# A change to a kernel

A Trainium2 kernel in raw Bass. Each change is traced through the code before it is run; then its result is given, and at the end why.

## The inputs

From the reference program:

~~~python
kernel_name = 'mk_flamingo_gated_d2_seqx_r4_995c9c'
~~~

The reference program's inputs, by name, type and shape:

~~~text
x: float32 [8, 256, 512]
ctx_2048: float32 [8, 256, 512]
g_xattn: float32 [2]
g_ffn: float32 [2]
L0_xattn_ssm_kernel: float32 [32, 512]
L0_xattn_D: float32 [32]
L0_ffn_w1: float32 [2048, 512]
L0_ffn_b1: float32 [2048]
L0_ffn_w2: float32 [512, 2048]
L0_ffn_b2: float32 [512]
L1_xattn_theta_w: float32 [128, 256]
L1_xattn_theta_b: float32 [128]
L1_xattn_phi_w: float32 [128, 256]
L1_xattn_phi_b: float32 [128]
L1_xattn_g_w: float32 [128, 256]
L1_xattn_g_b: float32 [128]
L1_xattn_ln_gamma: float32 [128, 512]
L1_xattn_ln_beta: float32 [128, 512]
L1_xattn_out_w: float32 [256, 128]
L1_xattn_out_b: float32 [256]
L1_ffn_w1: float32 [2048, 512]
L1_ffn_g1: float32 [512]
L1_ffn_w2: float32 [2048, 512]
L1_ffn_g2: float32 [512]
L1_ffn_w3: float32 [512, 2048]
L1_ffn_g3: float32 [2048]
~~~

## The kernel

This version passes the check below. Parts that the changes do not touch are left out, as marked.

~~~python
from contextlib import ExitStack, contextmanager
import concourse.bass as bass
from concourse import mybir
F32 = mybir.dt.float32
BF16 = mybir.dt.bfloat16
I16 = mybir.dt.int16
ALU = mybir.AluOpType
ACT = mybir.ActivationFunctionType
AX = mybir.AxisListType.X
RED = bass.bass_isa.ReduceOp
ds = bass.ds
P = 128
# ... lines 13 to 20 left out
    def done(self, ins):
        ins.then_inc(self.sem, 1)
        self.k += 1
    def wait(self):
        self.eng.wait_ge(self.sem, self.base + self.k)
    @contextmanager
    def loop(self, times, per):
        outer, before = self.base, self.k
# ... lines 29 to 33 left out
def flamingo_gated_block(nc, x_d, ctx_d, g_xattn_d, g_ffn_d, ssm_d, D_d, fw1_d, fb1_d, fw2_d, fb2_d,
                         theta_w_d, theta_b_d, phi_w_d, phi_b_d, g_w_d, g_b_d, gamma_d, beta_d,
                         out_w_d, out_b_d, bw1_d, bg1_d, bw2_d, bg2_d, bw3_d, bg3_d, out_d):
    NB, DM, L = x_d.shape
    HEADS = ssm_d.shape[0]
    HD = DM // HEADS
    FF = fw1_d.shape[0]
# ... lines 41 to 43 left out
    FT = FF // P
# ... lines 45 to 49 left out
    PAIRS = HD * 4 + HD // 2
# ... lines 51 to 56 left out
    with ExitStack() as ctx:
# ... lines 58 to 63 left out
        def cut(kib, words, dt=F32):
            a = arena[:, int(kib * KB):int(kib * KB) + words]
            return a if dt == F32 else a.bitcast(dt)
        turn = sb("turn", [P, 16 * KB])
        x_res = cut(0, NT * L).rearrange("p (t l) -> p t l", t=NT)
        ctxT = cut(32, ROWS * DM).rearrange("p (r c) -> p r c", r=ROWS)
        xn1 = cut(32, NT * L).rearrange("p (t l) -> p t l", t=NT)
        qT = cut(64, ROWS * DM).rearrange("p (r c) -> p r c", r=ROWS)
        ctx_nat = cut(96, NT * L).rearrange("p (t l) -> p t l", t=NT)
        raw = [cut(160, 2048), cut(168, 2048), cut(112, 2048), cut(120, 2048)]
        kv = cut(96, 2 * LB * NB * PAIRS).rearrange("p (s b n) -> p s b n", s=2, b=LB)
        at = 96 + 2 * LB * NB * PAIRS * 4 / 1024
        cdup = cut(at, 2 * ROWS * 12).rearrange("p (s r i) -> p s r i", s=2, r=ROWS)
        at += 2 * ROWS * 12 * 4 / 1024
        qdup = cut(at, 2 * ROWS * 16).rearrange("p (s r i) -> p s r i", s=2, r=ROWS)
        at += 2 * ROWS * 16 * 4 / 1024
        assert at <= 130
        hid = cut(0, NG * FT * L).rearrange("p (q f n) -> p q f n", q=NG, f=FT)
        order2 = [(q + 2) % NG for q in range(NG)]
        gated = cut(96, P)
        junk1 = cut(98, G * L).rearrange("p (j l) -> p j l", j=G)
        tmp1 = cut(98, NT * L * 3 // 8).rearrange("p (j l) -> p j l", l=L)
        xqT = cut(128, 4096, BF16).rearrange("p (k n) -> p k n", k=LB)
        fw1T = cut(144, 4096, BF16).rearrange("p (k f) -> p k f", k=LB)
        fw2T = cut(160, 4096, BF16).rearrange("p (f o) -> p f o", f=FT)
        hq = cut(128, 8192, BF16).rearrange("p (s f n) -> p s f n", s=2, f=FT)
        ctx3 = cut(32, NT * L).rearrange("p (t l) -> p t l", t=NT)
# ... lines 91 to 96 stand in the diff
        gx = cut(80, 2 * L).rearrange("p (s b l) -> p s b l", s=2, b=4)
        prob = cut(84, 2 * 4 * L).rearrange("p (s b t) -> p s b t", s=2, b=4)
        probT = cut(100, 4 * L).rearrange("p (b t) -> p b t", b=4)
        hln = [cut(108, L), cut(110, L), cut(160, L)]
        sil = cut(32, 4 * L).rearrange("p (c n) -> p c n", c=4)
        junk = cut(40, 2048)
        xg = cut(48, 2 * L).rearrange("p (j n) -> p j n", j=2)
        xq4T = cut(52, 2 * 512, BF16).rearrange("p (s k n) -> p s k n", s=2, k=8)
        qi4 = turn[:, 3072:3584].bitcast(I16)
        qb4 = turn[:, 3584:4096].bitcast(BF16)
        hh = cut(64, 2 * 2048).rearrange("p (s n) -> p s n", s=2)
        hg = cut(80, 2 * 2048).rearrange("p (s n) -> p s n", s=2)
        hqi = cut(96, 1024, I16)
        hqb = cut(100, 1024, BF16)
        hqT = cut(104, 1024, BF16).rearrange("p (f n) -> p f n", f=FT)
        g12 = cut(164, 2 * L).rearrange("p (j n) -> p j n", j=2)
        g3 = cut(168, 2048)
        wqi = turn[:, 0:2048].bitcast(I16).rearrange("p (s n) -> p s n", s=2)
        wqb = turn[:, 2048:4096].bitcast(BF16).rearrange("p (s n) -> p s n", s=2)
        x0 = turn[:, 0:4 * L].rearrange("p (s l) -> p s l", s=4)
        toep = cut(130, 4 * L).rearrange("p (s l) -> p s l", s=4)
        prod, half = [[m.rearrange("p (r n) -> p r n", r=ROWS) for m in (turn[:, a:a + ROWS * 32], turn[:, a + 1024:a + 1024 + ROWS * 32])]
                      for a in (0, 2048)]
        w2i = turn[:, 2048:3072].bitcast(I16)
        w2b = turn[:, 3072:4096].bitcast(BF16)
        hqi2 = turn[:, 0:2048].bitcast(I16).rearrange("p (s n) -> p s n", s=2)
# ... lines 123 to 138 left out
        sw2 = sb("sw2", [P, LB])
        iw2 = sb("iw2", [P, LB])
        sw2b = sb("sw2b", [P, L])
        diag = sw2b.rearrange("p (c n) -> p c n", c=LB)
        b2b = sb("b2b", [P, L])
        bn2 = sb("bn2", [P, 2, G, 6])
        mv2 = sb("mv2", [P, 2, G, 2])
        ve = sb("ve", [P, G])
        rstd2 = sb("rstd2", [P, 2, G])
        bn, mv, rstd = bn2[:, 0], mv2[:, 0], rstd2[:, 0]
        nmean = sb("nmean", [P, G])
        shift2 = sb("shift2", [P, 2, G])
        neg1 = sb("neg1", [P, G])
        row_sum = sb("row_sum", [P, G])
        neg_mean = sb("neg_mean", [P, G])
        sq_sum = sb("sq_sum", [P, G])
        amax = sb("amax", [P, NT])
        am1 = sb("am1", [P, 2])
        amg = sb("amg", [P, 2])
        sx = sb("sx", [P, 2])
        isx = sb("isx", [P, 2])
        s1 = sb("s1", [P, FT])
        hmax = sb("hmax", [P, NT + G - 1])
        late = sb("late", [P, 2048])
        wT3 = late[:, 0:8 * P].rearrange("p (n k) -> p n k", n=8)
        gamma = late[:, 1024:1536]
# ... lines 165 to 171 stand in the diff
        gbb = sb("gbb", [P, LAT])
        asum = sb("asum", [P, 3, FT])
        scol = sb("scol", [P, 3])
        stot = sb("stot", [P, 3])
        smean = sb("smean", [P, 3])
        inv_s = sb("inv_s", [P, 3])
        ath = sb("ath", [P, 3])
        sm = sb("sm", [P, 12])
        nmx = sb("nmx", [P, 4])
        rsum = sb("rsum", [P, 4])
        rrec = sb("rrec", [P, 4])
        q4 = sb("q4", [P, 36])
        ps = ctx.enter_context(nc.psum_tensor("ps", [P, 8, 512], F32))
# ... lines 185 to 191 stand in the diff
        c_rev c_tr c_out q_tr q_out st0 rs0 xn0_ready
# ... lines 193 to 199 stand in the diff
        st4 r4_ready qs_ready qi_ready qb_ready xT_tr xT_out upa_done upb_done
        sil_done h_done sq_done r5_ready hg_done qs3_ready hqi3_ready hqb_ready hT_tr hT_out dn_done fin_done
        stored dve_steps pool_steps act_steps tanh_done swd_ready swb_made swb_out""".split()
        S = {n: sem(n) for n in names}
        x1_back = [sem(f"x1_back{g}") for g in range(NG)]
        w_in = [sem(f"w_in{s}") for s in range(4)]
        w2_in = [sem(f"w2_in{s}") for s in range(2)]
        traw_in = [sem(f"traw_in{s}") for s in range(4)]
        tint_out = [sem(f"tint_out{s}") for s in range(4)]
        toep_in = [sem(f"toep_in{s}") for s in range(2)]
        x_in = [sem(f"x_in{g}") for g in range(NG)]
        c_in = [sem(f"c_in{g}") for g in range(NG)]
        block = ctx.enter_context(nc.Block())
        def bcast_rows(ap, n):
            return bass.AP(ap.tensor, ap.offset, [[0, P], [1, n]])
        order1 = [t for half in range(TB) for t in range(half, NT, TB)]
        pool_adds = [n for n in range(G, NT) if n % 2 == 1]
        def x1_made(eng, n):
            if n in pool_adds:
                eng.wait_ge(S["x1_pool"], pool_adds.index(n) + 1)
            else:
                eng.wait_ge(S["x1_out"], n + 1)
        def w1T_place(c):
            return fw1T[:, :, c * L:(c + 1) * L], bank_bf(2 * c, 2).rearrange("p (k n) -> p k n", k=LB)
        def w2T_place(c):
            return fw2T[:, :, c * P:(c + 1) * P], bank_bf(4 + 2 * (c % 2), 2).rearrange("p (f o) -> p f o", f=FT)
        @block.sync
        def _(sp):
            for g in range(NG):
                sp.dma_start(x_res[:, G * g:G * g + G, :], x_rows[:, G * g:G * g + G, :]).then_inc(x_in[g], 16)
                sp.dma_start(ctx_nat[:, G * g:G * g + G, :], ctx_rows[:, G * g:G * g + G, :]).then_inc(c_in[g], 16)
                if g == 0:
                    sp.dma_start(kpad[:, NPAD:KLEN], ssm_d).then_inc(S["k_in"], 16)
                    sp.dma_start(dcol[:, :], D_d.rearrange("(h o) -> h o", o=1)).then_inc(S["k_in"], 16)
                    sp.dma_start(gates[:, 0:2], bcast_rows(g_xattn_d, 2)).then_inc(S["gate_in"], 16)
                    sp.dma_start(gates[:, 2:4], bcast_rows(g_ffn_d, 2)).then_inc(S["gate_in"], 16)
            sp.wait_ge(S["d_added"], 1)
            sp.dma_start(kpad_d, kpad[:, :]).then_inc(S["k_stored"], 16)
            sp.dma_start(b1[:, :], fb1_d.rearrange("(f p) -> p f", p=P), allow_slow_non_contiguous=True).then_inc(S["small_in"], 16)
            sp.dma_start(b2b[:, :], bcast_rows(fb2_d, L)).then_inc(S["small_in"], 16)
            w1c = fw1_d.rearrange("(c j p) k -> c p j k", j=4, p=P)
            w2c = fw2_d.rearrange("(c p) f -> c p f", p=P)
            for c in range(4):
                if c >= 2:
                    sp.wait_ge(S["c_rev"], G * (c + 1))
                sp.dma_start(raw[c].rearrange("p (j k) -> p j k", j=4), w1c[c]).then_inc(w_in[c], 16)
            tsrc = [bw1_d.rearrange("(r s p) k -> r s p k", s=4, p=P), bw2_d.rearrange("(r s p) k -> r s p k", s=4, p=P),
                    bw3_d.rearrange("(r p) (s k) -> r s p k", p=P, s=4)]
            tdst = [tern_d[w].rearrange("(r s p k) -> r s p k", s=4, p=P, k=L) for w in range(2)]
            tdst.append(tern_d[2].rearrange("(r p s k) -> r s p k", p=P, s=4, k=L))
            def tern_load(w, r, c):
                sp.dma_start(traw[c], tsrc[w][ds(r, 1), c].rearrange("a p k -> (a p) k")).then_inc(traw_in[c], 16)
            def tern_step(second, w, r, more):
                for c in range(4):
                    n = 3 * FT * second + FT * w + 4 * r + c
                    sp.wait_ge(S["tern_used"], n + 1)
# ... lines 256 to 262 stand in the diff
            for second in range(2):
                for w in range(3):
                    with sp.Fori(0, 3) as r:
                        tern_step(second, w, r, True)
                    tern_step(second, w, 3, not (second and w == 2))
            for c in range(4):
                sp.wait_ge(tint_out[c], 16 * 3 * FT // 4)
            sp.dma_start(raw2[0], w2c[0]).then_inc(w2_in[0], 16)
            for g in range(NG):
                t = order1[G * g]
                x1_made(sp, G * g + G - 2)
                x1_made(sp, G * g + G - 1)
                rows = slice(t, t + TB * (G - 1) + 1, TB)
                sp.dma_start(x1_d[:, rows, :], x_res[:, rows, :]).then_inc(S["x1_saved"], 16)
            sp.wait_ge(S["x1_saved"], 16 * NG)
            for c in range(1, LB):
                if c == 1:
                    sp.wait_ge(S["xqb_ready"], NG)
                else:
                    sp.wait_ge(S["w2_used"], c - 1)
                sp.dma_start(raw2[c % 2], w2c[c]).then_inc(w2_in[c % 2], 16)
            for g in range(NG):
                sp.wait_ge(S["hqi_ready"], g + 1)
                if g == 0:
                    sp.wait_ge(S["hq_ready"], 1)
                sp.dma_start(x_res[:, G * g:G * g + G, :], x1_d[:, G * g:G * g + G, :]).then_inc(x1_back[g], 16)
            sp.wait_ge(S["hqi_ready"], 8)
            sp.dma_start(ctx3[:, :, :], ctx_rows).then_inc(S["ctx3_in"], 16)
            sp.wait_ge(S["hqi_ready"], 16)
            for j, w in enumerate((theta_w_d, phi_w_d, g_w_d)):
                sp.dma_start(w3raw[:, 2 * j:2 * j + 2, :], w.rearrange("l (d k) -> l d k", d=2)).then_inc(S["w3_in"], 16)
            sp.dma_start(w3raw[:, 6:8, :], out_w_d.rearrange("(o p) l -> p o l", o=2)).then_inc(S["w3_in"], 16)
            sp.dma_start(cols3[:, 0:1], theta_b_d.rearrange("(p o) -> p o", o=1)).then_inc(S["late_in"], 16)
            sp.dma_start(cols3[:, 1:2], phi_b_d.rearrange("(p o) -> p o", o=1)).then_inc(S["late_in"], 16)
            for o in range(2):
                sp.dma_start(cols3[:, 2 + o:3 + o],
                             out_b_d[o * P:(o + 1) * P].rearrange("(p o) -> p o", o=1)).then_inc(S["late_in"], 16)
            sp.dma_start(gbb[:, :], bcast_rows(g_b_d, LAT)).then_inc(S["late_in"], 16)
            sp.dma_start(gamma, gamma_d).then_inc(S["late_in"], 16)
            sp.dma_start(beta, beta_d).then_inc(S["late_in"], 16)
# ... lines 303 to 309 stand in the diff
            for n in range(4):
                turned(bw2T[:, :, n * L:(n + 1) * L], 1, n)
            for n in range(4):
                turned(bw3T[:, 4 * n:4 * n + 4, :], 2, n)
            sp.dma_start(g3, bcast_rows(bg3_d, FF)).then_inc(S["gs_in"], 16)
            sp.dma_start(g12[:, 0, :], bcast_rows(bg1_d, L)).then_inc(S["gs_in"], 16)
            sp.dma_start(g12[:, 1, :], bcast_rows(bg2_d, L)).then_inc(S["gs_in"], 16)
            with sp.Fori(0, NT) as t:
                sp.wait_ge(S["fin_done"], t + 2)
                sp.dma_start(out_rows[:, ds(t, 1), :], x_res[:, ds(t, 1), :]).then_inc(S["stored"], 16)
            sp.wait_ge(S["stored"], 16 * NT)
        @block.gpsimd
        def _(pool):
            po = Steps(pool, S["pool_steps"])
            pool.nop().then_inc(S["kv_ready"], 2)
            pool.memset(kpad[:, 0:NPAD], 0.0).then_inc(S["kz"], 1)
            pool.memset(identf[:, :], 0.0).then_inc(S["ident_zeroed"], 1)
            pool.memset(identb[:, :], 0.0).then_inc(S["ident_zeroed"], 1)
            pool.memset(mean_w[:, :], 1.0 / P).then_inc(S["consts_set"], 1)
            pool.memset(mhalf[:, :], -0.5).then_inc(S["consts_set"], 1)
            pool.memset(eps_ln[:, :], LN_EPS).then_inc(S["consts_set"], 1)
            pool.memset(neg1[:, :], -1.0).then_inc(S["consts_set"], 1)
            for n, value in ((1, 1.0), (2, RMS_EPS)):
                pool.memset(rms_w[:, n:n + 1], value).then_inc(S["consts_set"], 1)
            pool.wait_ge(S["ident_zeroed"], 2)
            for m in (identf, identb):
                pool.affine_select(out=m[:, :], in_=m[:, :], compare_op=ALU.not_equal, fill=1.0, base=0,
                                   pattern=[[-1, P]], channel_multiplier=1).then_inc(S["consts_set"], 1)
            pool.wait_ge(S["consts_set"], 8)
            def rsqrt(dst, var, eps, tmp, ready):
                n = dst.shape[1]
                po.done(pool.tensor_tensor(tmp, var, eps[:, 0:n], ALU.add))
                po.wait()
                pool.tensor_tensor(dst, tmp, mhalf[:, 0:n], ALU.pow).then_inc(ready, 1)
# ... lines 344 to 365 left out
            def pairs(h, u):
                pool.wait_ge(S["cd_ready"], h + 1)
                pool.wait_ge(S["y_ready"], h + 1)
                dst = kv[:, u].rearrange("p b (r n) -> p (b r) n", n=PAIRS)
                a = cdup[:, u, :, 0:8].unsqueeze(2).to_broadcast([P, ROWS, 4, 8])
                shifted = bass.AP(cdup.tensor, cdup[:, u].offset, [list(cdup.ap[0]), [12, ROWS], [1, 4], [1, 8]])
                pool.tensor_tensor(dst[:, :, 0:32].rearrange("p r (d i) -> p r d i", d=4), a, shifted, ALU.mult)
                pool.tensor_tensor(dst[:, :, 32:36], cdup[:, u, :, 0:4], cdup[:, u, :, 4:8],
                                   ALU.mult).then_inc(S["kv_ready"], 1)
            def add_halves(h, u):
# ... lines 376 to 379 left out
                pool.tensor_tensor(qT[:, :, ds(HD * h, HD)], x[:, :, 0:8], x[:, :, 8:16], ALU.add).then_inc(S["o_done"], 1)
# ... lines 381 to 390 left out
            pool.wait_ge(S["bsum_ready"], 1)
            pool.partition_all_reduce(stot[:, :], scol[:, :], P, RED.add).then_inc(S["bsum_all"], 1)
# ... lines 393 to 459 left out
            def ffn_body(t, s, nxt):
                if nxt:
# ... lines 462 to 478 left out
        def _(act):
            ac = Steps(act, S["act_steps"])
            act.nop().then_inc(S["gelu_done"], 4)
            def normalise_tile(dst, t, n, ready):
                g, j = n // G, n % G
                act.activation(dst, x_res[:, t, :], ACT.Identity, scale=rstd2[:, g % 2, j:j + 1],
                               bias=shift2[:, g % 2, j:j + 1]).then_inc(ready, 1)
            def c_copy(t):
                b, half = t // 2, t % 2
                act.wait_ge(S["c_tr"], t + 1)
                dst = ctxT[:, :, half * P:(half + 1) * P].rearrange("p (l b) c -> p l b c", b=NB)[:, :, b, :]
                act.activation(dst, ps[:, 4 + t % 2, :].rearrange("p (l c) -> p l c", l=LB), ACT.Copy).then_inc(S["c_out"], 1)
# ... lines 491 to 497 left out
            def quant(c):
# ... lines 499 to 501 left out
                for j in range(4):
                    f = 4 * c + j
                    last = act.activation(wqi[:, c % 2, j * L:(j + 1) * L], raw[c][:, j * L:(j + 1) * L],
                                          ACT.Copy, scale=iw1[:, f:f + 1])
                last.then_inc(S["w_used"], 1)
            toeplitz = bass.AP(kpad_d.tensor, kpad_d.offset + NPAD - (P - 1), [[2 * KLEN, HEADS // 2], [1, P], [KLEN, 2], [1, L]])
            def toep_load(r, s):
                act.dma_start(toep[:, 2 * s:2 * s + 2, :],
                              toeplitz[ds(r, 1)].rearrange("a p h l -> (a p) h l")).then_inc(toep_in[s], 16)
            act.wait_ge(S["gate_in"], 32)
            act.activation(tg[:, :], gates[:, :], ACT.Tanh).then_inc(S["tanh_done"], 1)
            act.wait_ge(S["k_stored"], 16)
            toep_load(0, 0)
            toep_load(1, 1)
            act.wait_ge(S["c_out"], NT)
            def repeat_c(h, u):
                act.wait_ge(S["kv_ready"], h + 1)
                csr = ctxT[:, :, ds(HD * h, HD)]
                act.activation(cdup[:, u, :, 0:8], csr, ACT.Copy)
                act.activation(cdup[:, u, :, 8:12], csr[:, :, 0:4], ACT.Copy).then_inc(S["cd_ready"], 1)
            repeat_c(0, 0)
            act.wait_ge(S["q_tr"], NT)
            for c in range(4):
                quant(c)
            repeat_c(1, 1)
            act.wait_ge(S["q_out"], NT)
            def repeat_q(h, u):
                act.wait_ge(S["prod_done"], h + 1)
                act.activation(qdup[:, u].rearrange("p r (d i) -> p r d i", d=2),
                               qT[:, :, ds(HD * h, HD)].unsqueeze(2).to_broadcast([P, ROWS, 2, 8]),
                               ACT.Copy).then_inc(S["qd_ready"], 1)
            def magnitudes(k, n):
                act.wait_ge(traw_in[n % 4], 16 * (2 * k + n // 4 + 1))
                col = asum.rearrange("p w r -> p (w r)")[:, ds(8 * k + n, 1)]
                act.activation(traw[n % 4], traw[n % 4], ACT.Abs, accum_out=col).then_inc(S["tern_used"], 1)
            def ternary(k):
                w, n = k // FT, k % 4
# ... lines 539 to 548 stand in the diff
                    repeat_c(2 * i + u + 2, u)
                    steps(u)
                if slot is not None:
                    act.wait_ge(S["y_ready"], 2 * i + 4)
                    toep_load(i + 2, slot)
            act.wait_ge(S["w_used"], 4)
            repeat_q(0, 0)
            def sums(i):
                def steps(u):
                    for n in range(4 * u, 4 * u + 4):
                        magnitudes(i, n)
# ... lines 560 to 573 stand in the diff
                    two_heads(2 * i + v2, sums(2 * i + v2), v2)
            two_heads(6, lambda u: None, 0)
            for i in range(7, 15):
                two_heads(i, values(i) if i > 7 else lambda u: values(7)(u) if u else None, i % 2 if i < 14 else None)
            repeat_q(HEADS - 1, 1)
            def x1_copy(n):
                act.wait_ge(S["back_tr"], n + 1)
                dst = tmp1[:, pool_adds.index(n), :] if n in pool_adds else x_res[:, order1[n], :]
                act.activation(dst, ps[:, n % 8, :], ACT.Copy,
                               accum_out=row_sum[:, n:n + 1] if n < G else None).then_inc(S["x1_out"], 1)
            def first_stats():
                act.wait_ge(S["x1_out"], G)
                ac.done(act.activation(neg_mean[:, :], row_sum[:, :], ACT.Copy, scale=-1.0 / L))
                ac.wait()
                for j in range(G):
                    ac.done(act.activation(junk1[:, j, :], x_res[:, order1[j], :], ACT.Square, bias=neg_mean[:, j:j + 1],
                                           accum_out=sq_sum[:, j:j + 1]))
                act.activation(mv2[:, 0, :, 0], neg_mean[:, :], ACT.Copy, scale=-1.0)
                ac.wait()
                act.activation(mv2[:, 0, :, 1], sq_sum[:, :], ACT.Copy, scale=1.0 / L).then_inc(S["st1"], G)
            def normalise_x1(n):
                if n % G == 0:
                    act.wait_ge(S["rs1"], n // G + 1)
                normalise_tile(xn1[:, order1[n], :], order1[n], n, S["xn1_ready"])
            for n in range(G):
                x1_copy(n)
            first_stats()
# ... lines 601 to 607 left out
            def quant_x(g):
# ... lines 609 to 611 left out
                act.activation(wqi[:, g % 2, 0:tiles * L], xn1[:, G * g:G * g + tiles, :].rearrange("p t l -> p (t l)"),
                               ACT.Copy, scale=isx[:, 0:1]).then_inc(S["xqi_ready"], 1)
            def gelu(r, q, tiles):
                for f in tiles:
                    act.wait_ge(S["mm1_done"], FT * r + f + 1)
                    act.activation(hid[:, q, f, :], ps[:, f % 4, :],
                                   ACT.Gelu, bias=b1[:, f:f + 1], scale=s1[:, f:f + 1]).then_inc(S["gelu_done"], 1)
# ... lines 619 to 623 left out
            first, second = range(FT // 2), range(FT // 2, FT)
            gelu(0, 2, first)
# ... lines 626 to 628 left out
            def w2_quant(c):
# ... lines 630 to 632 left out
                act.activation(w2i, raw2[c % 2], ACT.Copy, scale=iw2[:, c:c + 1]).then_inc(S["w2_used"], 1)
# ... lines 634 to 647 left out
            act.activation(*w2T_place(LB - 1), ACT.Copy).then_inc(S["w2T_out"], 1)
            act.wait_ge(S["swb_made"], 1)
            act.activation(sw2b[:, :], ps[:, 1, :], ACT.Copy, scale=float(P)).then_inc(S["swb_out"], 1)
            def quant_h(r, n):
                act.wait_ge(S["sx2_ready"], 1)
                for c in range(4):
# ... lines 654 to 657 left out
                    act.activation(hqi2[:, c % 2, 0:tiles * L],
                                   hid[:, r, 4 * c:4 * c + tiles, :].rearrange("p f n -> p (f n)"),
                                   ACT.Copy, scale=isx[:, 1:2]).then_inc(S["hqi_ready"], 1)
            quant_h(0, 0)
            for r in range(NG):
                if r + 1 < NG:
                    quant_h(r + 1, 0)
                for j in range(G):
                    k = G * r + j
                    act.wait_ge(S["mm2_done"], k + 1)
                    if k >= 2:
                        act.wait_ge(S["x2_done"], 4 + k - 1)
                    act.activation(tmp2[:, k % 2, :], ps[:, 2 * j, :], ACT.Copy).then_inc(S["a_out"], 1)
                if r == NG - 2:
                    act.wait_ge(S["btot_ready"], 1)
                    act.activation(ath[:, :], ath[:, :], ACT.Ln).then_inc(S["ath_ready"], 1)
            act.wait_ge(S["w3_tr"], 1)
            act.activation(wT3[:, :, :].rearrange("p a b -> p (a b)"), ps[:, 0:2, :].rearrange("p a b -> p (a b)"),
                           ACT.Copy).then_inc(S["w3_out"], 1)
            act.wait_ge(S["late_in"], 7 * 16)
            def proj_out(b, p):
                act.wait_ge(S["pj_ready"], 3 * b + 1)
                act.activation(thT[:, p, :], ps[:, 0, :], ACT.Identity, bias=cols3[:, 0:1])
                act.wait_ge(S["pj_ready"], 3 * b + 2)
                act.activation(phx[:, p, :], ps[:, 1, :], ACT.Identity, bias=cols3[:, 1:2]).then_inc(S["th_out"], 1)
            def exps(b, p):
                for k in range(4):
                    act.wait_ge(S["mx_ready"], 4 * b + k + 1)
                    act.activation(prob[:, p, k, :], ps[:, 3 + k, :], ACT.Exp, bias=nmx[:, k:k + 1],
                                   accum_out=rsum[:, k:k + 1]).then_inc(S["exp_done"], 1)
# ... lines 688 to 694 stand in the diff
                        relu(b - 1)
# ... lines 696 to 705 stand in the diff
                    last = act.activation(qi4[:, j * L:(j + 1) * L], xg[:, j, :], ACT.Copy, scale=q4[:, 9 + j:10 + j])
                last.then_inc(S["qi_ready"], 1)
# ... lines 708 to 716 stand in the diff
                act.wait_ge(S["xT_tr"], t + 1)
                act.activation(xq4T[:, s, :, :].rearrange("p k n -> p (k n)"), bank_bf(2), ACT.Copy).then_inc(S["xT_out"], 1)
            def silu(t, s, c):
                act.wait_ge(S["upa_done"], 4 * t + c + 1)
                act.activation(sil[:, c, :], ps[:, 3 + c % 2, :], ACT.Silu,
                               scale=q4[:, 11 + 2 * s:12 + 2 * s]).then_inc(S["sil_done"], 1)
            def h_quant(t, s):
                act.wait_ge(S["qs3_ready"], t + 1)
                for n in range(2):
                    act.activation(hqi[:, n * FF // 2:(n + 1) * FF // 2], hg[:, s, n * FF // 2:(n + 1) * FF // 2], ACT.Copy,
                                   scale=q4[:, 24:25]).then_inc(S["hqi3_ready"], 1)
            def h_out(t):
                for n in range(2):
                    act.wait_ge(S["hT_tr"], 2 * t + n + 1)
                    act.activation(hqT[:, 8 * n:8 * n + 8, :].rearrange("p f n -> p (f n)"), bank_bf(n),
                                   ACT.Copy).then_inc(S["hT_out"], 1)
            def h_squares(t, s, n):
                first, end = ((0, 3), (3, 4))[n]
                act.wait_ge(S["h_done"], 4 * t + end + 2)
                sl = slice(first * L, end * L)
                act.activation(junk[:, sl], hh[:, s, sl], ACT.Square, scale=FF ** -0.5,
                               accum_out=q4[:, 16 + n:17 + n]).then_inc(S["sq_done"], 1)
            def ffn_body(t, s, nxt, prev):
                silu(t, s, 0)
                if prev:
                    h_quant(t - 1, 1 - s)
                silu(t, s, 1)
                silu(t, s, 2)
                if prev:
                    h_out(t - 1)
                if nxt:
                    x_quant(t + 1)
                if not prev:
# ... lines 750 to 752 left out
                if nxt:
# ... lines 754 to 764 left out
        def _(pe):
            pe.nop().then_inc(S["y_ready"], 2)
            pe.wait_ge(S["consts_set"], 8)
            def weight_T(up, src, dst):
                for n in range(16):
                    kk, j = n // 4, n % 4
                    at = j * L + kk * P if up else n * P
                    last = pe.transpose(dst[:, n * P:(n + 1) * P], src[:, at:at + P], identb[:, :])
# ... lines 773 to 808 left out
            for n, t in enumerate(order1):
# ... lines 810 to 821 left out
                for l in range(LB):
                    src = qT[:, l * NB + b, half * P:(half + 1) * P]
                    last = pe.matmul(ps[:, n % 8, l * P:(l + 1) * P], src, gated, start=not added, stop=not added or l == LB - 1)
                last.then_inc(S["back_tr"], 1)
            pe.wait_ge(S["x1_out"], NT)
            def rows_T(g):
# ... lines 828 to 830 left out
                dst = bank_bf(4 + 2 * (g % 2), 2)
                for n in range(16):
                    last = pe.transpose(dst[:, n * P:(n + 1) * P], wqb[:, g % 2, n * P:(n + 1) * P], identb[:, :])
                last.then_inc(S["xq_tr"], 1)
            def mm1(r, tiles):
                pe.wait_ge(S["xq_out"], r + 1)
                for f in tiles:
                    pe.wait_ge(S["gelu_done"], FT * r + f + 1)
                    for k in range(LB):
                        last = pe.matmul(ps[:, f % 4, :], fw1T[:, k, f * P:(f + 1) * P], xqT[:, k, ds(L * r, L)],
# ... lines 841 to 898 left out
            def project(b, p):
                pe.wait_ge(S["x3_done"], 2 * b + 2)
                for d in range(2):
                    last = pe.matmul(ps[:, 0, :], wT3[:, d, :], ctx3[:, ds(2 * b + d, 1), :].rearrange("p a t -> p (a t)"),
# ... lines 903 to 924 left out
            def attn_body(b, p, nxt, prev):
                if nxt:
                    project(b + 1, 1 - p)
                    if prev:
                        out_proj(b - 1, b + 2)
                if nxt:
                    pe.wait_ge(S["pn_ready"], 4 * b + 4)
                    for k in range(4):
                        for tb in range(4):
                            last = prob_T(p, tb, k)
                        last.then_inc(S["pt_tr"], 1)
                else:
                    pe.wait_ge(S["exp_done"], 4 * b + 4)
                    for tb in range(4):
                        pe.wait_ge(S["pn_ready"], 4 * b + tb + 1)
                        for k in range(4):
                            last = prob_T(p, tb, k)
                            if tb == 3:
                                last.then_inc(S["pt_tr"], 1)
                if not nxt:
                    pe.wait_ge(S["nvar_ready"], NB - 1)
                    pe.wait_ge(S["gx_out"], NB)
                    x_T(0)
                    pe.wait_ge(S["ln_ready"], b)
                pe.wait_ge(S["gx_out"], b + 1)
                for k in range(4):
                    pe.wait_ge(S["pt_out"], 4 * b + k + 1)
                    last = pe.matmul(ps[:, 7, :], gx[:, p, k, :], probT[:, k, :], start=(k == 0), stop=(k == 3))
                last.then_inc(S["tx_done"], 1)
                if not nxt:
                    out_proj(b - 1, NB)
                if nxt:
                    scores(b + 1, 1 - p)
                if nxt:
                    pe.wait_ge(S["gx_out"], b + 2)
                    latent_mean(b)
# ... lines 961 to 970 left out
            attn_body(0, 0, True, False)
            with pe.Fori(0, NB // 2 - 1) as i:
                for u in range(2):
                    attn_body(2 * i + 1 + u, (1 + u) % 2, True, True)
            attn_body(NB - 1, 1, False, True)
# ... lines 976 to 983 left out
            def hidden_T(t):
                for n in range(2):
                    pe.wait_ge(S["hqb_ready"], 2 * t + n + 1)
                    for f in range(8):
                        last = pe.transpose(bank_bf(n)[:, f * P:(f + 1) * P], hqb[:, (8 * n + f) * P:(8 * n + f + 1) * P],
                                            identb[:, :])
                    last.then_inc(S["hT_tr"], 1)
            def down(t, first, end):
                if first % 8 == 0:
                    pe.wait_ge(S["hT_out"], 2 * t + first // 8 + 1)
                if first == 0:
                    pe.wait_ge(S["fin_done"], t + 1)
                for f in range(first, end):
                    last = pe.matmul(ps[:, 7, :], hqT[:, f, :], bw3T[:, f, :], start=(f == 0), stop=(f == FT - 1))
                if end == FT:
                    last.then_inc(S["dn_done"], 1)
            def ffn_body(t, s, nxt, prev):
                pe.wait_ge(S["xT_out"], t + 1)
                up(t, s, (0, 1, 2))
                if prev:
                    hidden_T(t - 1)
                up(t, s, (3,))
                if prev:
                    down(t - 1, 0, 8)
                    down(t - 1, 8, 12)
                if nxt:
# ... lines 1010 to 1016 stand in the diff
            up(0, 0, (2, 3))
            out_proj(NB - 1, NB)
            pe.wait_ge(S["nvar_ready"], NB)
            x_T(1)
            with pe.Fori(0, NT // 2 - 1) as i:
                for u in range(2):
                    ffn_body(2 * i + 1 + u, (1 + u) % 2, True, True)
            ffn_body(NT - 1, 1, False, True)
            hidden_T(NT - 1)
            down(NT - 1, 0, 8)
            down(NT - 1, 8, FT)
        @block.vector
        def _(v):
            dv = Steps(v, S["dve_steps"])
            v.nop().then_inc(S["prod_done"], 2)
            v.nop().then_inc(S["w2T_out"], 2)
            v.nop().then_inc(S["o_done"], 2)
            v.nop().then_inc(S["x2_done"], 4)
            v.nop().then_inc(S["x3_done"], 6)
            v.nop().then_inc(S["h_done"], 2)
            v.nop().then_inc(S["fin_done"], 1)
            def settle():
                v.memset(q4[:, 23:24], 0.0)
            def stats(tiles, g, ready, used, made=None):
                u = g % 2
                if g >= 2:
                    v.wait_ge(used, g - 1)
                for j, src in enumerate(tiles):
                    if made:
                        made(j)
                    last = v.bn_stats(bn2[:, u, j, :], src)
# ... lines 1048 to 1051 left out
            def q_copy(t):
                b, half = t // 2, t % 2
                v.wait_ge(S["q_tr"], t + 1)
                dst = qT[:, :, half * P:(half + 1) * P].rearrange("p (l b) c -> p l b c", b=NB)[:, :, b, :]
                v.tensor_copy(dst, ps[:, 6 + t % 2, :].rearrange("p (l c) -> p l c", l=LB)).then_inc(S["q_out"], 1)
# ... lines 1057 to 1068 left out
            def scales(s, i, src, ready):
                dv.done(v.tensor_reduce(s, src, AX, ALU.max, apply_absolute_value=True))
# ... lines 1071 to 1074 left out
            def weights_out(c):
                v.wait_ge(S["wT_made"], c + 1)
                dst, src = w1T_place(c)
                v.tensor_copy(dst, src).then_inc(S["wT_out"], 1)
# ... lines 1079 to 1114 left out
            v.wait_ge(S["tern_used"], 3 * FT)
            v.tensor_reduce(scol[:, :], asum[:, :, :], AX, ALU.add).then_inc(S["bsum_ready"], 1)
            head(12, 0)
            head(13, 1)
            v.wait_ge(S["bsum_all"], 1)
            dv.done(v.tensor_scalar(smean[:, :], stot[:, :], 1.0 / (FF * L), None, ALU.mult))
            dv.wait()
            dv.done(v.tensor_scalar(inv_s[:, :], smean[:, :], QUANT_EPS, None, ALU.add))
            dv.wait()
            v.reciprocal(inv_s[:, :], inv_s[:, :]).then_inc(S["binv_ready"], 1)
# ... lines 1125 to 1162 left out
            def hid_max(n, first):
                v.wait_ge(S["gelu_done"], 4 * n + 4 + 4)
                dv.done(v.tensor_reduce(hmax[:, ds(n, 1)], hid_all[:, ds(first, 4 * L)], AX, ALU.max,
# ... lines 1166 to 1179 left out
            v.tensor_tensor(ath[:, :], ath[:, :], smean[:, :], ALU.mult).then_inc(S["btot_ready"], 1)
# ... lines 1181 to 1235 left out
            def attn_stats(b):
                for d in range(2):
                    last = v.bn_stats(bn[:, d, :], x_res[:, ds(2 * b + d, 1), :].rearrange("p a l -> p (a l)"))
# ... lines 1239 to 1243 left out
            def attn_x(b, p):
                v.wait_ge(S["rs3"], b + 1)
                for d in range(2):
                    last = v.tensor_scalar(xnb[:, p, d, :], x_res[:, ds(2 * b + d, 1), :].rearrange("p a l -> p (a l)"),
# ... lines 1248 to 1266 left out
            v.wait_ge(S["ath_ready"], 1)
# ... lines 1268 to 1310 left out
            def attn_end(b):
                for o in range(2):
                    row = ds(2 * b + o, 1)
# ... lines 1314 to 1318 left out
                for o in range(2):
                    xr = x_res[:, ds(2 * b + o, 1), :].rearrange("p a t -> p (a t)")
                    v.scalar_tensor_tensor(out=xr, in0=tmp3[:, o, :], scalar=tg[:, 1:2], in1=xr,
                                           op0=ALU.mult, op1=ALU.add).then_inc(S["x3_done"], 1)
            def x_stats(t):
                dv.done(v.bn_stats(bn[:, 0, :], x_res[:, ds(t, 1), :].rearrange("p a l -> p (a l)")))
# ... lines 1325 to 1327 left out
            def x_gain(t):
                v.wait_ge(S["st4"], t + 1)
                for j in range(2):
                    dv.done(v.scalar_tensor_tensor(out=xg[:, j, :], in0=x_res[:, ds(t, 1), :].rearrange("p a l -> p (a l)"),
# ... lines 1332 to 1347 left out
            def attn_body(b, p, nxt, nxt2, prev):
                if nxt and not nxt2:
                    v.wait_ge(S["gs_in"], 48)
                    x_stats(0)
                    x_gain(0)
                    x_max(0)
                if nxt2:
                    attn_stats(b + 2)
                if nxt:
                    gx_copy(b + 1, 1 - p)
                if nxt2:
                    attn_x(b + 2, p)
                if prev and nxt:
                    attn_end(b - 1)
                if nxt and not nxt2:
                    x_scales(0, 0)
                if not nxt:
                    x_stats(1)
                    x_gain(1)
                    x_max(1)
                latent_stats(b)
                if not nxt:
                    attn_end(b - 1)
                    x_scales(1, 1)
                if nxt:
                    row_max(b + 1)
                if nxt2:
                    latent_ln(b)
                if nxt:
                    normalise(b + 1, 1 - p)
                if nxt and not nxt2:
                    x_widen(0)
                    latent_ln(b)
# ... lines 1381 to 1386 left out
            attn_body(0, 0, True, True, False)
            with dv.loop(NB // 2 - 2, 2 * 11) as i:
                for u in range(2):
                    attn_body(2 * i + 1 + u, (1 + u) % 2, True, True, True)
            attn_body(NB - 3, 1, True, True, True)
            attn_body(NB - 2, 0, True, False, True)
            attn_body(NB - 1, 1, False, False, True)
# ... lines 1394 to 1414 left out
            def h_widen(t):
                for n in range(2):
                    v.wait_ge(S["hqi3_ready"], 2 * t + n + 1)
                    sl = slice(n * FF // 2, (n + 1) * FF // 2)
                    v.tensor_copy(hqb[:, sl], hqi[:, sl]).then_inc(S["hqb_ready"], 1)
            def finish(t, s):
                v.wait_ge(S["dn_done"], t + 1)
                xr = x_res[:, ds(t, 1), :].rearrange("p a l -> p (a l)")
                v.scalar_tensor_tensor(out=xr, in0=ps[:, 7, :], scalar=q4[:, 25 + s:26 + s], in1=xr,
                                       op0=ALU.mult, op1=ALU.add).then_inc(S["fin_done"], 1)
            def ffn_body(t, s, nxt, nxt2, prev, prev2):
                if prev2:
                    finish(t - 2, s)
                if prev:
                    h_scales(t - 1, 1 - s)
                gate(t, s, 0)
                if nxt and prev:
                    x_gain(t + 1)
                if prev:
                    h_widen(t - 1)
                gate(t, s, 1)
                if not prev:
                    latent_ln(NB - 1)
                if nxt and prev:
# ... lines 1439 to 1443 left out
                if nxt:
                    x_widen(t + 1)
                gate(t, s, 3)
                if not prev:
# ... lines 1448 to 1467 left out
def kernel(**inputs):
# ... lines 1469 to 1473 left out
    for name in _INS:
        a = np.ascontiguousarray(inputs[name])
        arrays[f"in_{name}"] = a
        args.append(nc.dram_tensor(f"in_{name}", a.shape, mybir.dt.from_np(a.dtype), kind="ExternalInput").ap())
    shape = inputs["x"].shape
    args.append(nc.dram_tensor("out_x", shape, F32, kind="ExternalOutput").ap())
    flamingo_gated_block(nc, *args)
    return run_bass_kernel_spmd(nc, [arrays], core_ids=[0]).results[0]["out_x"]
~~~

## The check

Each version is built for the chip and then run in the instruction-level simulator with its race detector on. The run must end, and the outputs must be finite and agree with the reference within bounds. A version can fail by a data race, a semaphore race, a deadlock, NaN or inf, wrong values, a read of memory that it has not written, or a refusal by the build. The simulator fills memory that was never written with NaN and refuses most reads of bytes that still belong to an earlier tile. The race detector takes semaphore waits and drains, with what follows from them, as order. Queue order serves between TensorE's matmuls and transposes, except in the row-tile case below; on another engine it does not order a compute instruction's write after an earlier compute instruction's read, whatever the distance. It also counts as data races, when nothing orders them, two engines on one PSUM bank and 32-partition quadrant, reads included; two matmuls from different row tiles of one tiling mode into one bank and quadrant; and two Pool instructions in which different Q7 cores both read or both write the same 16 partitions, the cores being counted from each operand's start partition. A wait on an engine's compute instruction covers its earlier compute instructions. Most reads of SBUF or PSUM bytes last written under another tensor's name are refused, padding included.

## Change 1, to the kernel above

~~~diff
--- before.py
+++ after.py
@@ -91,6 +91,7 @@
         bw1T = cut(112, 4096, BF16).rearrange("p (k f) -> p k f", k=LB)
         bw2T = cut(128, 4096, BF16).rearrange("p (k f) -> p k f", k=LB)
         bw3T = cut(144, 4096, BF16).rearrange("p (f o) -> p f o", f=FT)
+        bw_all = cut(112, 3 * 4096).rearrange("p (n k) -> p n k", n=12)
         xnb = cut(64, 2 * 2 * L).rearrange("p (s d l) -> p s d l", s=2, d=2)
         thT = cut(72, 2 * L).rearrange("p (s t) -> p s t", s=2)
         phx = cut(76, 2 * L).rearrange("p (s t) -> p s t", s=2)
@@ -165,7 +166,6 @@
         beta = late[:, 1536:2048]
         raw2 = [late[:, :], turn[:, 0:2048]]
         tint = late[:, 0:1024].bitcast(I16).rearrange("p (s n) -> p s n", s=4)
-        tbf = late[:, 0:1024].bitcast(BF16).rearrange("p (s n) -> p s n", s=4)
         traw = [cut(138, L), cut(140, L), cut(142, L), late[:, 1024:1536]]
         w3raw = cut(100, 8 * P).rearrange("p (n k) -> p n k", n=8)
         cols3 = sb("cols3", [P, 4])
@@ -185,7 +185,7 @@
         def bank_bf(b, n=1):
             return ps[:, b:b + n, :].rearrange("p b n -> p (b n)").bitcast(BF16)
         kpad_d = nc.dram_tensor("kpad_d", [HEADS, KLEN], F32, kind="Internal").ap()
-        tern_d = nc.dram_tensor("tern_d", [3, FF * L], BF16, kind="Internal").ap()
+        tern_d = nc.dram_tensor("tern_d", [3, FF * L], I16, kind="Internal").ap()
         x1_d = nc.dram_tensor("x1_d", [P, NT, L], F32, kind="Internal").ap()
         names = """consts_set ident_zeroed small_in gate_in k_in kz d_added k_stored
         w2_scaled w2_used w2b_ready w2T_made w2T_out w_used sw_ready wqb_ready wT_made wT_out xn1_ready
@@ -193,7 +193,7 @@
         kv_ready y_ready cd_ready qd_ready prod_done o_done tern_used
         gated_made back_tr x1_out x1_pool b2_ready xb_added st1 rs1 x1_saved amax_ready amax_all sx_ready s1_ready xqi_ready xqb_ready xq_tr xq_out
         mm1_done gelu_done hmax_ready hmax_all sx2_ready hqi_ready hq_ready mm2_done a_out x2_done
-        bsum_ready bsum_all binv_ready bw_in btot_ready ath_ready
+        bsum_ready bsum_all binv_ready bw_in bw_ready btot_ready ath_ready
         w3_in w3_tr w3_out late_in gs_in ctx3_in
         st3 rs3 xn3_ready pj_ready th_out gx_out sc_ready mx_ready exp_done pn_ready pt_tr pt_out tx_done
         stat_in stat_done nvar_ready rsx_ready ln_ready relu_done wt_done x3_done
@@ -256,7 +256,7 @@
                     if more:
                         tern_load(w if not isinstance(r, int) else (w + 1) % 3, r + 1 if not isinstance(r, int) else 0, c)
                     if second:
-                        sp.dma_start(tdst[w][ds(r, 1), c].rearrange("a p k -> (a p) k"), tbf[:, c, :]).then_inc(tint_out[c], 16)
+                        sp.dma_start(tdst[w][ds(r, 1), c].rearrange("a p k -> (a p) k"), tint[:, c, :]).then_inc(tint_out[c], 16)
             sp.wait_ge(S["c_tr"], NT)
             for c in range(4):
                 tern_load(0, 0, c)
@@ -303,7 +303,7 @@
             def turned(dst, w, n):
                 rows = tern_d[w].rearrange("(f k) -> f k", k=L if w < 2 else FF)
                 src = rows[n * L:(n + 1) * L, :] if w < 2 else rows[:, n * L:(n + 1) * L]
-                sp.dma_start_transpose(dst, src).then_inc(S["bw_in"], 16)
+                sp.dma_start_transpose(dst.bitcast(I16), src).then_inc(S["bw_in"], 16)
             for n in range(4):
                 turned(bw1T[:, :, n * L:(n + 1) * L], 0, n)
             sp.wait_ge(S["mm2_done"], NT)
@@ -539,10 +539,7 @@
                 act.wait_ge(traw_in[n], 16 * (3 * FT // 4 + k // 4 + 1))
                 if k >= 4:
                     act.wait_ge(tint_out[n], 16 * (k // 4))
-                ac.done(act.activation(tint[:, n, :], traw[n], ACT.Tanh, scale=inv_s[:, w:w + 1]))
-            def widen(k):
-                ac.wait()
-                act.activation(tbf[:, k % 4, :], tint[:, k % 4, :], ACT.Copy).then_inc(S["tern_used"], 1)
+                act.activation(tint[:, n, :], traw[n], ACT.Tanh, scale=inv_s[:, w:w + 1]).then_inc(S["tern_used"], 1)
             def two_heads(i, steps, slot):
                 for u in range(2):
                     repeat_q(2 * i + u + 1, 1 - u)
@@ -560,14 +557,11 @@
                 return steps
             def values(i):
                 def steps(u):
-                    first = max(0, 16 * (2 * i + u - 15) // 5)
-                    last = 16 * (2 * i + u - 14) // 5
-                    if first == 0:
-                        act.wait_ge(S["binv_ready"], 1)
-                    for k in range(first, last):
-                        ternary(k)
-                    for k in range(first, last):
-                        widen(k)
+                    for k in range(16 * (2 * i + u - 15) // 5, 16 * (2 * i + u - 14) // 5):
+                        if k == 0:
+                            act.wait_ge(S["binv_ready"], 1)
+                        if k >= 0:
+                            ternary(k)
                 return steps
             with act.Fori(0, 3) as i:
                 for v2 in range(2):
@@ -688,7 +682,10 @@
             def relu(b):
                 act.wait_ge(S["ln_ready"], b + 1)
                 act.activation(hln[2], hln[1], ACT.Relu).then_inc(S["relu_done"], 1)
-            def attn_body(b, p, nxt, prev):
+            def values_widen(n):
+                w = bw_all[:, ds(n, 1), :].rearrange("p a k -> p (a k)")
+                act.activation(w.bitcast(BF16), w.bitcast(I16), ACT.Copy).then_inc(S["bw_ready"], 1)
+            def attn_body(b, p, nxt, prev, widen=None):
                 if nxt:
                     proj_out(b + 1, 1 - p)
                     if prev:
@@ -696,10 +693,14 @@
                 for k in range(4):
                     act.wait_ge(S["pt_tr"], 4 * b + k + 1)
                     act.activation(probT[:, k, :], ps[:, 3 + k, :], ACT.Copy).then_inc(S["pt_out"], 1)
+                if widen is not None:
+                    values_widen(widen)
                 if nxt:
                     exps(b + 1, 1 - p)
                 else:
                     relu(b - 1)
+                if widen is not None:
+                    values_widen(widen + 1)
             def x_quant(t):
                 act.wait_ge(S["qs_ready"], t + 1)
                 for j in range(2):
@@ -708,9 +709,10 @@
             proj_out(0, 0)
             exps(0, 0)
             attn_body(0, 0, True, False)
+            act.wait_ge(S["bw_in"], 16 * 12)
             with act.Fori(0, NB // 2 - 1) as i:
                 for u in range(2):
-                    attn_body(2 * i + 1 + u, (1 + u) % 2, True, True)
+                    attn_body(2 * i + 1 + u, (1 + u) % 2, True, True, 4 * i + 2 * u)
             x_quant(0)
             attn_body(NB - 1, 1, False, True)
             def x_out(t, s):
@@ -1010,7 +1012,7 @@
                     x_T(t + 1)
                 if prev:
                     down(t - 1, 12, FT)
-            pe.wait_ge(S["bw_in"], 16 * 12)
+            pe.wait_ge(S["bw_ready"], 12)
             pe.wait_ge(S["xT_out"], 1)
             up(0, 0, (0, 1))
             latent_mean(NB - 1)
~~~

### Trace

1. Hunks in order.
 - `bw_all` is an F32 view at 112 KiB, 12288 words in 12 rows.
 - `tbf` is deleted, and `tint` stays.
 - `tern_d` becomes I16.
 - A semaphore `bw_ready` is added.
 - SP stores `tint[:, c, :]` instead of `tbf[:, c, :]`.
 - `turned` transposes into `dst.bitcast(I16)`.
 - `ternary(k)` now raises `tern_used` itself; `widen` and its `ac.done`/`ac.wait` go.
 - `values` is rewritten as one loop.
 - ACT gains `values_widen`, called twice per `attn_body` of the loop, after a wait on `bw_in` for 192.
 - PE waits `bw_ready` 12 instead of `bw_in` 192.

2. Geometry. `x_res = cut(0, NT * L)` is followed by other views at 32 KiB, so NT*L is 8192 words. With `late` split at 512-word steps, L = 512 and NT = 16. FT = 16 follows from `fw2T`, and NB = 8 with TB = 2. `bw_all` spans 112 + 48 = 160 KiB. `bw1T` is 112–128, `bw2T` 128–144 and `bw3T` 144–160, each 4096 words. Each row of `bw_all` is 1024 words, or 2048 two-byte values, so rows 0–3, 4–7 and 8–11 tile the three weights exactly. Nothing in 160–162 (`hln[2]`) is touched. No SBUF is added.

3. Does the new range in `values` cover the same k? For i=7, u=1: 16*0//5 = 0 to 16*1//5 = 3, so k = 0, 1, 2. For i=8, u=0: 3 to 6. For i=8, u=1: 6 to 9. A middle case, i=11, u=0: 16*7//5 = 22 to 25. The last, i=14, u=1: 16*14//5 = 44 to 48. The total is 48 = 3*FT. `values(7)` with u=0 is never called, and its `k >= 0` guard would hold anyway. The wait on `binv_ready` comes at k == 0, before the first use of `inv_s`.

4. Store handshake. SP waits `tern_used` at 48 + 16w + 4r + c + 1 in the second pass. ACT's k-th `ternary` gives the (48 + k + 1)-th increment, attached to the Tanh instruction that writes `tint[:, n, :]`, so the DMA reads completed data. The DMA load into `traw[c]` issued on the same wait comes after the Tanh read. Could ACT overwrite `tint[n]` while its store is in flight? At k = 4, `act.wait_ge(tint_out[n], 16 * (k // 4))` asks for 16, which is the store of k = 0; at k = 47 it asks for 176, meaning 11 stores of slot 3. Each `tint_out` slot semaphore has one store in flight, so the full count is meaningful. The slot hazard closes on that wait.

5. Removed steps. `ac.done` and `ac.wait` leave as a pair: the count k in `Steps` no longer includes 48, and the semaphore no longer receives 48. `first_stats` later uses its own counts on the same base, and those stay consistent. The old wait ordered ACT's write and read of `tint`; that read no longer exists.

6. DRAM path. `tern_d` is I16 and `tint` is I16, so the store is not a cast, which HWDGE would not allow. The transpose source is I16 and its destination is a same-size bitcast. The Trainium skill's page on DMA lists transposes as 2-byte, with bf16 and fp16 as the examples. The X-bar moves bytes, and int16 is 2-byte. Whether the builder tests width or name is not printed; that remains a risk. The DRAM writes precede the reads by `sp.wait_ge(tint_out[c], 16 * 3 * FT // 4)`, 192 per slot, equal to 12 stores.

7. Loop of widening. `act.Fori(0, NB // 2 - 1)` has three trips. Trip 0: u=0 gives rows 0, 1 and u=1 gives 2, 3. Trip 1: rows 4–7. Trip 2: 4*2 + 2 = 10, so rows 10, 11, after 8, 9. Every row is converted exactly once, which matters because a second pass would read bf16 bits as integers. The `bw_ready` total is 12, the value PE waits for. `attn_body(0, ...)` and `attn_body(NB - 1, ...)` leave `widen=None`. Row 0 is handled by `is not None`, so a zero value is not skipped.

8. Is the widening ordered after the transposes? `bw_in` receives 4+4+4 increments of 16, 192 in all. ACT waits for the full 192, so completion of every one is implied, and no partial count is used. Rows of `bw1T` cut across the four column pieces, but all are landed. Element-wise in-place conversion with equal element size reads each value before writing it at the same address, in a single instruction, so no second instruction competes.

9. Does this wait close a cycle? SP reaches the twelfth transpose after `hqi_ready` 16, the small loads and `mm2_done` NT. Those are met by the FFN phase, which ACT has passed before `proj_out(0, 0)`. SP's remaining waits before the twelfth transpose name nothing from the attention loop. PE and DVE merely stall at the second attention trip. PE then reaches its wait on `bw_ready` after its own attention bodies; ACT's last two rows need `pt_tr` and `mx_ready` for b = 6, and also the `exps` of 7, all produced by bodies that precede PE's wait in the printed order. The left-out PE lines between are not visible.

10. Do others use 112–160 during attention? `prob` ends at 100, `probT` at 108, and `hln` is at 108, 110 and 160. `g12` is at 164 and `g3` at 168. Of ACT's own earlier reads there, those of `traw` at 138–144 completed before `tern_used` let SP go on, and SP's transposes and `bw_in` follow, so ACT's new writes are ordered after them. PE's earlier reads of `hq` precede `mm2_done`. Its later reads through `bw1T`, `bw2T` and `bw3T` come after `bw_ready`, the first being `up(0, 0, (0, 1))`.

11. Operand legality. ACT reads int16 and writes bf16 in SBUF, both element-aligned: row starts are 4096 bytes apart. Values -1, 0 and 1 are exact. `bitcast` is applied after a `ds` with a loop register; the offset must scale from words to halves. That pattern is not otherwise printed, so a builder refusal or wrong offset is possible but unsupported. One added semaphore keeps the list, under 200 by rough count, within the 256 on the core, of which some are reserved. Copy is in every table set, so no wrong table is read.

12. Weighing. No race, lost count or cycle was found. The riskiest new access is the in-place widening of `bw_all` against the transposes and PE's matmuls; it is closed by `act.wait_ge(S["bw_in"], 16 * 12)` on one side and `pe.wait_ge(S["bw_ready"], 12)` on the other. Residual doubt sits with the int16 transpose and the bitcast of a dynamic slice. The forecast is that the version passes.

Verdict before the run: it passes the check (chance of passing: 85 in 100).

### Result

The version passed the check.

## Why change 1 passed

A near version produced NaN or inf:

~~~text
NonfiniteError: late has 21777 nan elements, 33.22906494140625%
~~~

From that version to this one:

~~~diff
--- before.py
+++ after.py
@@ -167,5 +167,4 @@
         raw2 = [late[:, :], turn[:, 0:2048]]
         tint = late[:, 0:1024].bitcast(I16).rearrange("p (s n) -> p s n", s=4)
-        tbf = late[:, 0:1024].bitcast(BF16).rearrange("p (s n) -> p s n", s=4)
         traw = [cut(138, L), cut(140, L), cut(142, L), late[:, 1024:1536]]
         w3raw = cut(100, 8 * P).rearrange("p (n k) -> p n k", n=8)
@@ -187,5 +186,5 @@
             return ps[:, b:b + n, :].rearrange("p b n -> p (b n)").bitcast(BF16)
         kpad_d = nc.dram_tensor("kpad_d", [HEADS, KLEN], F32, kind="Internal").ap()
-        tern_d = nc.dram_tensor("tern_d", [3, FF * L], BF16, kind="Internal").ap()
+        tern_d = nc.dram_tensor("tern_d", [3, FF * L], I16, kind="Internal").ap()
         x1_d = nc.dram_tensor("x1_d", [P, NT, L], F32, kind="Internal").ap()
         names = """consts_set ident_zeroed small_in gate_in k_in kz d_added k_stored
@@ -258,5 +257,5 @@
                         tern_load(w if not isinstance(r, int) else (w + 1) % 3, r + 1 if not isinstance(r, int) else 0, c)
                     if second:
-                        sp.dma_start(tdst[w][ds(r, 1), c].rearrange("a p k -> (a p) k"), tbf[:, c, :]).then_inc(tint_out[c], 16)
+                        sp.dma_start(tdst[w][ds(r, 1), c].rearrange("a p k -> (a p) k"), tint[:, c, :]).then_inc(tint_out[c], 16)
             sp.wait_ge(S["c_tr"], NT)
             for c in range(4):
@@ -305,5 +304,5 @@
                 rows = tern_d[w].rearrange("(f k) -> f k", k=L if w < 2 else FF)
                 src = rows[n * L:(n + 1) * L, :] if w < 2 else rows[:, n * L:(n + 1) * L]
-                sp.dma_start_transpose(dst, src).then_inc(S["bw_in"], 16)
+                sp.dma_start_transpose(dst.bitcast(I16), src).then_inc(S["bw_in"], 16)
             for n in range(4):
                 turned(bw1T[:, :, n * L:(n + 1) * L], 0, n)
~~~

The two-byte values written by `ternary` are integers -1, 0 and 1. An int16 -1 has every bit set, and those bits read as bf16 are a NaN. The change postpones the conversion to `values_widen`, so the raw integers travel through the store, `tern_d` and the transposes. All three must keep the integer type: `tint[:, c, :]` as source, `tern_d` declared `I16`, and `dst.bitcast(I16)` on the transpose.

The near version stored `tbf[:, c, :]`, a bf16 view of the same bytes in `late`. Its message names `late` with 21777 NaN elements, 33.229%. That makes 65536 elements, which is P * L = 128 * 512, one slot of `tint`; about a third of them are -1. So the check most likely fired on the first such store, before the DRAM type or the transpose mattered. The rule, that a value which a DMA store reads under a float dtype must be finite, is inferred from the message. Before the change `widen` had put real bf16 values under `tbf`.

Later, `w.bitcast(I16)` reads the integers and `w.bitcast(BF16)` receives finite values. `act.wait_ge(S["bw_in"], 16 * 12)` puts this after all twelve transposes, and `pe.wait_ge(S["bw_ready"], 12)` puts PE's use after all twelve conversions. On a chip a same-dtype copy and a two-byte transpose should carry the bits unchanged, so the near fault looks like the checker's only; not run.

The trace in hindsight. The forecast was right. Steps 7 and 8 carried it: twelve rows converted once each, after the full `bw_in` count of 192 and before PE's wait. Step 6 checked the integer types only for casts and for X-bar legality, and missed what the near run shows: int16 -1 under a bf16 name is NaN. The pass settles its doubt about an int16 transpose, and step 11's about `bitcast` after `ds`, for this builder and simulator. Step 9 leaned on left-out PE lines, and step 11's semaphore total was a rough count.

To carry over. When a dtype conversion is moved past a store, a DRAM buffer or a transpose, check the dtype of every view in between: int16 -1 read under a bf16 view is a NaN to the simulator, even where the transfer only copies bits.
